# A change to a kernel

A Trainium2 kernel in Tile for eight cores. Each change is traced through the code before it is run; then its result is given, and at the end why.

## The inputs

From the reference program:

~~~python
kernel_name = 'mk_conv_preact_d1_conv_nhwc768_r2_8650c2'
_drawn_inputs = setup_float32
def setup_float32(seed: int=0):
    np.random.seed(seed)
    _w = jnp.asarray
    def _rec_inputs():
        import jax
        import jax.numpy as jnp
        _gk = jax.random.key(0)
        x = -0.0002221 + 1 * jax.random.normal(jax.random.fold_in(_gk, 1), (8, 32, 32, 384), jnp.float32)
        return x
    x = _rec_inputs()
    def _L0_conv_setup():
        import jax, jax.numpy as jnp
        import numpy as np
        DIM = 384
        NUM_BLOCKS = 4
        BLOCK = DIM // NUM_BLOCKS
        SCALE = 0.02
        def _block_mul(t, w):
            return jnp.einsum('...bd,bdk->...bk', t, w)
        key = jax.random.key(0)
        ks = jax.random.split(key, 7)
        x = jax.random.normal(ks[0], (8, 32, 32, DIM), dtype=jnp.float32)
        w1 = SCALE * jax.random.normal(ks[1], (2, NUM_BLOCKS, BLOCK, BLOCK), dtype=jnp.float32)
        b1 = SCALE * jax.random.normal(ks[2], (2, NUM_BLOCKS, BLOCK), dtype=jnp.float32)
        w2 = SCALE * jax.random.normal(ks[3], (2, NUM_BLOCKS, BLOCK, BLOCK), dtype=jnp.float32)
        b2 = SCALE * jax.random.normal(ks[4], (2, NUM_BLOCKS, BLOCK), dtype=jnp.float32)
        lim = 1.0 / np.sqrt(DIM)
        bias_w = jax.random.uniform(ks[5], (DIM, DIM), minval=-lim, maxval=lim, dtype=jnp.float32)
        bias_b = jax.random.uniform(ks[6], (DIM,), minval=-lim, maxval=lim, dtype=jnp.float32)
        return {'x': x, 'w1': w1, 'b1': b1, 'w2': w2, 'b2': b2, 'bias_w': bias_w, 'bias_b': bias_b}
    _L0_conv_all = _L0_conv_setup()
    _L0_conv_in = {k: v for k, v in _L0_conv_all.items() if k in ('w1', 'b1', 'w2', 'b2', 'bias_w', 'bias_b')}
    del _L0_conv_all
    return {'x': x, 'L0_conv_w1': _L0_conv_in['w1'], 'L0_conv_b1': _L0_conv_in['b1'], 'L0_conv_w2': _L0_conv_in['w2'], 'L0_conv_b2': _L0_conv_in['b2'], 'L0_conv_bias_w': _L0_conv_in['bias_w'], 'L0_conv_bias_b': _L0_conv_in['bias_b']}
def setup_float32(seed=0):
    import zlib
    import numpy as np
    out = dict(_drawn_inputs(seed))
    spreads = {}
    factors = {'L0_conv_b1': 8.0}
    for name, (base, spread) in spreads.items():
        noise = np.random.default_rng([zlib.crc32(name.encode()), seed]).standard_normal(out[name].shape)
        drawn = base * np.exp(spread * noise) if base else spread * noise
        out[name] = jnp.asarray(drawn.astype(out[name].dtype))
    for name, factor in factors.items():
        out[name] = (out[name] * factor).astype(out[name].dtype)
    return out
def setup_inputs():
    return {k: jnp.asarray(v).astype(jnp.bfloat16) for k, v in setup_float32(0).items()}
~~~

## The kernel

This version passes the check below.

~~~python
import numpy as np
import ml_dtypes
from concourse import mybir, bass
from concourse.libnrt import PhysicalAddress, get_dma_mask_from_physical, logical_to_physical_core_id
BF = mybir.dt.bfloat16
F32 = mybir.dt.float32
AF = mybir.ActivationFunctionType
ALU = mybir.AluOpType
def input_shard_spec():
    return {"x": (("core_a", "core_b", "hbm"), None, None, None)}
def _tables():
    th = 2 * np.pi / 32
    n = np.arange(32)
    D = np.zeros((4, 32, 16, 4, 2))
    for h4 in range(4):
        for k in range(16):
            D[h4, :, k, h4, 0] = np.cos(th * k * n)
            D[h4, :, k, h4, 1] = -np.sin(th * k * n)
        D[h4, :, 0, h4, 1] = np.cos(np.pi * n)
    D = D.reshape(128, 128)
    I = np.eye(128)
    C = np.cos(th * np.outer(n, n))
    S = np.sin(th * np.outer(n, n))
    G3 = np.zeros((2, 32, 2, 2, 2, 32))
    for k in range(2):
        G3[k, :, 0, 0, k] = C / 32
        G3[k, :, 0, 1, k] = -S / 32
        G3[k, :, 1, 0, k] = S / 32
        G3[k, :, 1, 1, k] = C / 32
    G32 = np.tile(G3[0][:, :, :, 0].reshape(32, 128), (4, 1))
    G3 = G3.reshape(2, 8, 4, 256).transpose(1, 0, 2, 3)
    G3 = np.tile(G3.reshape(64, 256), (2, 1))
    C5 = C.reshape(32, 4, 2, 4) / 32
    S5 = S.reshape(32, 4, 2, 4) / 32
    HA = np.zeros((2, 2, 32, 2, 2, 4, 2, 2, 4, 2))
    for k in range(2):
        for w in range(2):
            HA[k, w, :, k, 0, :, :, w, :, 0] = C5
            HA[k, w, :, k, 1, :, :, w, :, 0] = -S5
            HA[k, w, :, k, 0, :, :, w, :, 1] = S5
            HA[k, w, :, k, 1, :, :, w, :, 1] = C5
    H0 = HA[:, :, :, 0].copy()
    H0[0, 0, :, :, :, :, 0, :, 1] = 0
    HA = HA.reshape(128, 512)
    H0 = H0.reshape(128, 256)
    H16 = np.zeros((128, 4, 2, 2, 4, 2))
    H16[0:32, :, :, 0, :, 1] = C5
    H16[32:64, :, :, 0, :, 1] = -S5
    H16[65, :, :, 0, :, 0] = 1.0
    H16 = H16.reshape(128, 128)
    W7 = np.zeros((4, 2, 2, 4, 2, 2, 2, 4, 32))
    for p in range(8):
        for kk in range(2):
            kw = 2 * p + kk
            re = (1.0 if kw == 0 else 2.0) * np.cos(th * kw * n)
            im = np.cos(np.pi * n) if kw == 0 else -2.0 * np.sin(th * kw * n)
            for h4 in range(4):
                for e in range(2):
                    W7[p % 4, e, kk, h4, 0, p // 4, e, h4] = re
                    W7[p % 4, e, kk, h4, 1, p // 4, e, h4] = im
    W7 = W7.reshape(128, 512)
    WB = np.zeros((128, 4, 32))
    kw = np.arange(1, 16)[:, None]
    WB[66, 0] = 1.0 + 2.0 * np.cos(th * kw * n).sum(0) + np.cos(np.pi * n)
    WB[67, 0] = -2.0 * np.sin(th * kw * n).sum(0)
    WB = WB.reshape(128, 128)
    CB = np.tile(WB[67:68], (128, 1))
    g = np.arange(96) // 12
    A = (g[:, None] == g[None, :]) / 12288.0
    bf = lambda a: np.ascontiguousarray(a).astype(ml_dtypes.bfloat16)
    return (bf(D), bf(I),
            bf(np.concatenate([G3, G32], 1)),
            bf(np.concatenate([HA, H0, H16, WB, W7, CB], 1)), A.astype(np.float32))
def kernel(tc, ins, outs):
    nc = tc.nc
    x = ins["x"]
    out = outs[0]
    tA, tI, tB, tC, tM = _tables()
    dA = nc.inline_tensor(tA, name="tab_a")
    dI = nc.inline_tensor(tI, name="tab_i")
    dB = nc.inline_tensor(tB, name="tab_b")
    dC = nc.inline_tensor(tC, name="tab_c")
    dM = nc.inline_tensor(tM, name="tab_m")
    xv = x.rearrange("b h w c -> (b h w) c").rearrange("(t p) c -> p t c", p=128)
    ov = out.rearrange("b h w c -> (b h w) c").rearrange("(r t p) c -> r p t c", p=128, r=8)
    E = mybir.EngineType
    with tc.sbuf_pool(name="sb", bufs=1) as pool:
        xs = pool.tile([128, 8, 384], BF, name="xs")
        ta = pool.tile([128, 128], BF, name="ta")
        idt = pool.tile([128, 128], BF, name="idt")
        tb = pool.tile([128, 384], BF, name="tb")
        tcc = pool.tile([128, 1664], BF, name="tcc")
        mm = pool.tile([96, 96], F32, name="mm")
        xsq = pool.tile([128, 8, 384], BF, name="xsq")
        w1c = pool.tile([96, 4, 2, 2, 96], BF, name="w1c")
        w2i = pool.tile([128, 3, 96], BF, name="w2i")
        w2n = pool.tile([96, 2, 4, 96], BF, name="w2n")
        w4 = pool.tile([128, 2, 2, 3, 96], BF, name="w4")
        bwn = pool.tile([128, 3, 384], BF, name="bwn")
        b2c = pool.tile([96, 4], BF, name="b2c")
        b2f = pool.tile([96, 4], F32, name="b2f")
        b2k = pool.tile([96, 4, 128], BF, name="b2k")
        scr = pool.tile([128, 2], F32, name="scr")
        eps = pool.tile([128, 1], F32, name="eps")
        ones = pool.tile([128, 1], BF, name="ones")
        wrm = pool.tile([128, 512], BF, name="wrm")
        T24 = pool.tile([128, 4, 96], BF, name="T24")
        gat = pool.tile([128, 8, 8, 384], BF, name="gat")
        osb = pool.tile([128, 8, 384], BF, name="osb")
        Dm = ta[:]
        Id = idt[:]
        G3 = tb[:, 0:256].rearrange("p (i n) -> p i n", i=2)
        G32 = tb[:, 256:384].rearrange("p (i n) -> p i n", i=2)
        HA = tcc[:, 0:512].rearrange("p (k i t m) -> p k i t m", k=2, i=2, t=4)
        H0 = tcc[:, 512:768].rearrange("p (i t m) -> p i t m", i=2, t=4)
        H16 = tcc[:, 768:896].rearrange("p (t m) -> p t m", t=4)
        WB = tcc[:, 896:1024]
        CB = tcc[0:96, 1536:1664]
        W7 = tcc[:, 1024:1536].rearrange("p (q e m) -> p q e m", q=2, e=2)
        nc.vector.memset(wrm[:], 0.0)
        nc.vector.memset(scr[:], 1.0)
        nc.vector.memset(eps[:], 1e-5)
        nc.vector.memset(ones[:], 1.0)
        nc.gpsimd.memset(T24[:], 0.0)
        Y = pool.tile([97, 4, 1024], BF, name="Y")
        Yz = pool.tile([96, 4, 128], BF, name="Yz")
        Y16 = pool.tile([97, 4, 32], BF, name="Y16")
        Yr = Y[0:96].rearrange("p j (a g w h r) -> p j a g w h r", a=8, g=8, w=2, h=4)
        YW = Y[0:96].rearrange("p j (a g e) -> p (j a) g e", a=8, g=8)
        w1s = pool.tile([97, 4, 2, 192], BF, name="w1s")
        w1, w2, b1, b2 = (ins["L0_conv_" + n] for n in ("w1", "w2", "b1", "b2"))
        w2v = w2.rearrange("r b (i j) k -> (b i) r j k", j=3)
        T24f = T24[:].rearrange("p b k -> p (b k)")
        nc.sync.dma_start(out=xs[:, 0:2], in_=xv[:, 0:2])
        nc.scalar.dma_start(out=ta[:], in_=dA[:, :])
        nc.sync.dma_start(out=xs[:, 2:4], in_=xv[:, 2:4])
        nc.scalar.dma_start(out=xs[:, 4:6], in_=xv[:, 4:6])
        nc.sync.dma_start(out=xs[:, 6:8], in_=xv[:, 6:8])
        nc.sync.dma_start(out=w1c[:, :, 0, 1], in_=w1[1].rearrange("b d k -> d b k"))
        nc.sync.dma_start(out=mm[:], in_=dM[:, :])
        nc.sync.dma_start(out=w1c[:, :, 0, 0], in_=w1[0].rearrange("b d k -> d b k"))
        nc.sync.dma_start(out=idt[:], in_=dI[:, :])
        nc.sync.dma_start(out=w2n[:], in_=w2.rearrange("r b d k -> d r b k"))
        nc.sync.dma_start(out=bwn[:], in_=ins["L0_conv_bias_w"].rearrange("(s p) c -> p s c", p=128))
        for r in range(2):
            nc.sync.dma_start(out=w1s[96:97, :, 0, 96 * r:96 * r + 96], in_=b1[r:r + 1])
        nc.sync.dma_start(out=w4[:, 0, 0], in_=w2v[:, 0])
        nc.sync.dma_start(out=w2i[:], in_=w2v[:, 1])
        nc.sync.dma_start(out=tb[:], in_=dB[:, :])
        nc.sync.dma_start(out=tcc[:], in_=dC[:, :])
        nc.sync.dma_start(out=b2c[:], in_=b2[0].rearrange("b k -> k b"))
        nc.sync.dma_start(out=T24f[67:68], in_=b2[1:2].rearrange("r b k -> r (b k)"))
        nc.sync.dma_start(out=T24f[66:67], in_=b2[0:1].rearrange("r b k -> r (b k)"))
        nc.sync.dma_start(out=T24f[65:66], in_=ins["L0_conv_bias_b"].rearrange("(o c) -> o c", o=1))
        nc.scalar.activation(out=scr[:, 1:2], in_=scr[:, 0:1], func=AF.Sqrt)
        nc.vector.memset(Y[96:97], 0.0)
        nc.vector.memset(Y[96:97].rearrange("p j (a g w h r) -> p j a g w h r", a=8, g=8, w=2, h=4)[:, :, :, 0, :, 0, 0], 32.0)
        nc.vector.memset(Y16[96:97], 0.0)
        nc.vector.memset(Y16[96:97, :, 0:1], 32.0)
        w2T = pool.tile([96, 2, 4, 96], BF, name="w2T")
        bwS = pool.tile([96, 4, 384], BF, name="bwS")
        P = [pool.tile([128, 2, 2, 4, 96], BF, name=f"P{g}") for g in range(2)]
        P4 = pool.tile([128, 2, 96], BF, name="P4")
        R = [pool.tile([128, 3, 2, 4, 32], BF, name=f"R{t}") for t in range(4)]
        R4 = pool.tile([128, 3, 2, 32], BF, name="R4")
        T2 = [pool.tile([128, 2, 2, 4, 96], BF, name=f"T2{g}") for g in range(2)]
        U = [pool.tile([128, 2, 384], BF, name=f"U{t}") for t in range(4)]
        dcs = pool.tile([96, 4, 32], F32, name="dcs")
        st = pool.tile([96, 8], F32, name="st")
        nm32 = pool.tile([96, 4], F32, name="nm32")
        m2 = pool.tile([96, 4], F32, name="m2")
        nv = pool.tile([96, 4], F32, name="nv")
        sd = pool.tile([96, 4], F32, name="sd")
        rs = pool.tile([96, 4], F32, name="rs")
        rs32 = pool.tile([96, 4], F32, name="rs32")
        mms = nc.tensor.matmul
        v, s = nc.vector, nc.scalar
        TT = [(0, 1), (2, 3)]
        with tc.manual_schedule(engines={E.PE, E.Activation, E.DVE, E.Pool}):
            def evac(dst, src, eng):
                if eng == 0:
                    s.copy(out=dst, in_=src)
                else:
                    v.tensor_copy(out=dst, in_=src)
            pA = tc.psum_pool(name="pA", bufs=1)
            p1 = tc.psum_pool(name="p1", bufs=1, side="right")
            pool_of = {"a": pA.__enter__()}
            pp = p1.__enter__()
            turn = {"a": 0, "b": 0}
            def ps(tag):
                turn[tag] ^= 1
                return pool_of[tag].tile([128, 2, 512], F32, name="ps" + tag, tag=f"{tag}{1 - turn[tag]}")
            spt = ps("a")
            sp = spt[:, 0]
            for i in range(5):
                mms(spt[:, 1], wrm[:, 0:128], wrm[:], start=True, stop=True)
            mms(sp[0:96, 0:4], wrm[:, 0:96], wrm[:, 0:4], start=True, stop=False)
            pt = [None] * 8
            def D(t):
                if t == 4:
                    pt4 = ps("a")
                    pt[t] = pt4[:, 0]
                else:
                    pt[t] = pp.tile([128, 512], F32, name="pt", tag=f"pt{(0, 1, 2, 3, 0, 0, 1, 2)[t]}")
                for b in range(4):
                    mms(pt[t][0:96, b * 128:(b + 1) * 128], xs[:, t, 96 * b:96 * b + 96], Dm, start=True, stop=True)
            def sq(t, e):
                if e == 0:
                    s.activation(out=xsq[:, t], in_=xs[:, t], func=AF.Square)
                elif e == 1:
                    v.tensor_tensor(out=xsq[:, t], in0=xs[:, t], in1=xs[:, t], op=ALU.mult)
                else:
                    nc.gpsimd.tensor_tensor(out=xsq[:, t], in0=xs[:, t], in1=xs[:, t], op=ALU.mult)
            def sqm(t, stop=False):
                for b in range(4):
                    mms(sp[0:96, b:b + 1], xsq[:, t, 96 * b:96 * b + 96], ones[:], start=False, stop=(stop and b == 3))
            def dc(t, e):
                evac(dcs[:, :, 4 * t:4 * t + 4], pt[t][0:96].rearrange("p (b n) -> p b n", b=4)[:, :, 0:8:2], e)
            def ev(t, e):
                evac(YW[:, :, t], pt[t][0:96].rearrange("p (a e) -> p a e", e=16), e)
            def ev5(k):
                evac(YW[:, 16 * k:16 * k + 16, 5], pt[5][0:96, 256 * k:256 * k + 256].rearrange("p (a e) -> p a e", e=16), 0)
            def add(t, u, eng):
                eng.tensor_tensor(out=xsq[:, t], in0=xsq[:, t], in1=xsq[:, u], op=ALU.add)
            sq(0, 2)
            sq(1, 1)
            D(0)
            sq(2, 2)
            dc(0, 0)
            ev(0, 0)
            D(1)
            sq(3, 1)
            dc(1, 1)
            ev(1, 1)
            D(2)
            sq(4, 2)
            add(0, 2, nc.gpsimd)
            add(1, 3, v)
            dc(2, 0)
            ev(2, 0)
            D(3)
            sq(5, 1)
            sq(7, 1)
            add(5, 7, v)
            dc(3, 1)
            D(4)
            sq(6, 0)
            dc(4, 0)
            ev(4, 0)
            D(5)
            dc(5, 1)
            D(6)
            D(7)
            dc(6, 0)
            ev(6, 0)
            ev5(0)
            dc(7, 1)
            v.tensor_reduce(out=st[:, 0:4], in_=dcs[:], axis=mybir.AxisListType.X, op=ALU.add)
            turn["a"] = 1
            pw = ps("a")
            for t in (1, 4, 5, 6, 0):
                sqm(t, t == 0)
            mn = pp.tile([128, 512], F32, name="pt", tag="pt1")
            mms(mn[0:96, 0:4], mm[:], st[:, 0:4], start=True, stop=True)
            s.copy(out=st[:, 4:8], in_=sp[0:96, 0:4])
            ev(7, 0)
            ev5(1)
            ev(3, 1)
            v.tensor_scalar(out=nm32[:], in0=mn[0:96, 0:4], scalar1=-32.0, scalar2=None, op0=ALU.mult)
            v.scalar_tensor_tensor(out=m2[:], in0=nm32[:], scalar=-1.0 / 32, in1=mn[0:96, 0:4], op0=ALU.mult, op1=ALU.mult)
            v.tensor_scalar(out=w1c[:, :, 1, 0], in0=w1c[:, :, 0, 1], scalar1=-1.0, scalar2=None, op0=ALU.mult)
            mms(sp[0:96, 12:16], mm[:], st[:, 4:8], start=True, stop=True)
            for r in (1, 0):
                for b in range(4):
                    mms(pw[0:96, r, b * 96:(b + 1) * 96], w2n[:, r, b], Id[0:96, 0:96], start=True, stop=True)
            nc.gpsimd.tensor_copy(out=w1c[:, :, 1, 1], in_=w1c[:, :, 0, 0])
            nc.gpsimd.tensor_copy(out=Yz[:], in_=Y[0:96, :, 1:256:2])
            nc.gpsimd.memset(Yz[:].rearrange("p j (a g w h) -> p j a g w h", a=2, g=8, w=2)[:, :, 0, :, 0, :], 0.0)
            pb = [pp.tile([128, 512], F32, name="pt", tag=f"pt{(3, 1, 2, 0)[b]}") for b in range(4)]
            for b in range(4):
                for sc in range(3):
                    mms(pb[b][0:96, sc * 128:(sc + 1) * 128], bwn[:, sc, 96 * b:96 * b + 96], Id, start=True, stop=True)
            for i in range(2):
                mms(pb[i][:, 384:512], wrm[:, 0:128], wrm[:, 0:128], start=True, stop=True)
            v.tensor_tensor(out=nv[:], in0=sp[0:96, 12:16], in1=m2[:], op=ALU.subtract)
            v.tensor_copy(out=w1s[0:96, 0, :, 0:97:96], in_=w1c[:, 0, :, :, 0])
            s.activation(out=sd[:], in_=nv[:], func=AF.Sqrt, bias=eps[0:96])
            s.copy(out=w2T[:, 1], in_=pw[0:96, 1, 0:384].rearrange("p (b k) -> p b k", b=4))
            s.copy(out=w2T[:, 0], in_=pw[0:96, 0, 0:384].rearrange("p (b k) -> p b k", b=4))
            v.reciprocal(out=rs[:], in_=sd[:])
            for b in range(4):
                o, i = w1s[0:96, b].rearrange("p i k -> p (i k)"), w1c[:, b].rearrange("p i r k -> p (i r k)")
                v.tensor_scalar(out=o, in0=i, scalar1=rs[:, b:b + 1], scalar2=None, op0=ALU.mult)
                if b == 0:
                    v.tensor_scalar(out=rs32[:], in0=rs[:], scalar1=1.0 / 32, scalar2=None, op0=ALU.mult)
            for b in (0, 3, 1, 2):
                if b == 3:
                    v.tensor_scalar(out=bwS[:, b], in0=pb[b][0:96, 0:384], scalar1=rs32[:, b:b + 1], scalar2=None,
                                    op0=ALU.mult)
                else:
                    s.mul(out=bwS[:, b], in_=pb[b][0:96, 0:384], mul=rs32[:, b:b + 1])
            p1.__exit__(None, None, None)
            p2 = tc.psum_pool(name="p2", bufs=1, side="right")
            pool_of["b"] = p2.__enter__()
            for b in range(4):
                nc.gpsimd.tensor_scalar(out=Yr[:, b, 0, :, 0, :, 0], in0=Yr[:, b, 0, :, 0, :, 0], scalar1=nm32[:, b:b + 1],
                                        scalar2=None, op0=ALU.add)
            nc.gpsimd.tensor_copy(out=Y16[0:96].rearrange("p j (g h) -> p j g h", g=8), in_=Yr[:, :, 0, :, 0, :, 1])
            nc.gpsimd.tensor_scalar(out=w4[:, 1, 0], in0=w2i[:], scalar1=-1.0, scalar2=None, op0=ALU.mult)
            nc.gpsimd.tensor_copy(out=b2f[:], in_=b2c[:])
            for b in range(4):
                nc.gpsimd.tensor_scalar(out=b2k[:, b], in0=CB, scalar1=b2f[:, b:b + 1], scalar2=None, op0=ALU.mult)
            def W2(pr, r, js):
                for i, j in enumerate(js):
                    for b in range(4):
                        mms(pr[32 * b:32 * b + 32, i, 384:480], w2T[:, r[i], b, j:j + 94:3], w2n[:, 1, b],
                            start=True, stop=True)
            def S2(g):
                pr = [ps("ab"[g]), ps("ab"[g])]
                if g == 0:
                    W2(pr[0], (1, 1), (0, 1))
                else:
                    W2(pr[0], (0, 0), (0, 1))
                    W2(pr[1], (0, 1), (2, 2))
                for b in range(4):
                    for i, t in reversed(list(enumerate(TT[g]))):
                        o = pr[b // 2][:, b % 2, 192 * i:192 * i + 192]
                        mms(o, Y[:, b, 256 * t:256 * t + 256:2], w1s[:, b, 0], start=True, stop=False)
                        mms(o, Yz[:, b] if t == 0 else Y[0:96, b, 256 * t + 1:256 * t + 256:2], w1s[0:96, b, 1],
                            start=False, stop=True)
                    if g == 0 and b == 3:
                        for r in range(2):
                            for c in range(4):
                                lo, hi = 32 * c, 32 * c + 32
                                mms(pr[1][lo:hi, r, 384:480], Y16[:, c], w1s[:, c, 0, 96 * r:96 * r + 96], start=True, stop=True,
                                    tile_position=(0, lo))
                    if b % 2:
                        k = b // 2
                        evac(P[g][:, :, :, 2 * k:2 * k + 2].rearrange("p t r b k -> p b (t r) k"),
                             pr[k][:, :, 0:384].rearrange("p b (a k) -> p b a k", a=4), k)
                if g == 0:
                    evac(P4[:], pr[1][:, :, 384:480], 1)
                    s.mul(out=w4[:, 1, 1, 0:2], in_=pr[0][:, :, 384:480], mul=-1.0)
                    nc.gpsimd.tensor_tensor(out=w4[:, 1, 1, 0:2], in0=w4[:, 1, 1, 0:2], in1=w4[:, 0, 0, 0:2], op=ALU.add)
                else:
                    s.copy(out=w4[:, 0, 1, 0:2], in_=pr[0][:, :, 384:480])
                    v.tensor_copy(out=w4[:, 0, 1, 2], in_=pr[1][:, 0, 384:480])
                    v.scalar_tensor_tensor(out=w4[:, 1, 1, 2], in0=pr[1][:, 1, 384:480], scalar=-1.0, in1=w4[:, 0, 0, 2],
                                           op0=ALU.mult, op1=ALU.add)
            def S3(g):
                pr = [ps("ab"[g]), ps("ab"[g])]
                if g == 1:
                    for j in range(3):
                        for ri in range(2):
                            for b in range(4):
                                lo, hi = 32 * b, 32 * b + 32
                                o = pr[0][lo:hi, j // 2, 384 + 64 * (j % 2):448 + 64 * (j % 2)]
                                mms(o, P4[lo:hi, ri, j:j + 94:3],
                                    G32[lo:hi, ri],
                                    start=(ri == 0), stop=(ri == 1), tile_position=(lo, lo))
                for i in range(2):
                    for j in range(3):
                        for ri in range(2):
                            for k in range(2):
                                lo, hi = 64 * k, 64 * k + 64
                                mms(pr[i][:, k, j * 128:(j + 1) * 128],
                                    P[g][lo:hi, i, ri].rearrange("p b k -> p (b k)")[:, j:j + 382:3], G3[lo:hi, ri],
                                    start=(ri == 0), stop=(ri == 1), tile_position=(lo, 0))
                if g == 1:
                    s.activation(out=R4[:, 0:2].rearrange("p j r n -> p (j r n)"), in_=pr[0][:, 0, 384:512], func=AF.Relu)
                    s.activation(out=R4[:, 2].rearrange("p r n -> p (r n)"), in_=pr[0][:, 1, 384:448], func=AF.Relu)
                for i, t in enumerate(TT[g]):
                    src = pr[i][:, :, 0:384].rearrange("p k (a n) -> p k a n", a=6)
                    dst = R[t][:].rearrange("p j r (k w) n -> p k (j r) (w n)", k=2)
                    if i == 0:
                        s.activation(out=dst, in_=src, func=AF.Relu)
                    else:
                        v.tensor_scalar(out=dst, in0=src, scalar1=0.0, scalar2=None, op0=ALU.max)
            def S4(g):
                pr = [ps("ab"[g]), ps("ab"[g])]
                for i, t in enumerate(TT[g]):
                    for j in range(3):
                        for ri in range(2):
                            for b in range(4):
                                lo, hi = 32 * b, 32 * b + 32
                                mms(pr[b // 2][:, b % 2, 192 * i:192 * i + 192], R[t][lo:hi, j, ri].rearrange("p g k -> p (g k)"),
                                    w4[lo:hi, ri, :, j], start=(j == 0 and ri == 0), stop=(j == 2 and ri == 1),
                                    tile_position=(lo, 0))
                for k in range(2):
                    evac(T2[g][:, :, :, 2 * k:2 * k + 2].rearrange("p t r b k -> p b (t r) k"),
                         pr[k][:, :, 0:384].rearrange("p b (a k) -> p b a k", a=4), k)
            S2(0)
            S2(1)
            S3(0)
            S3(1)
            S4(0)
            S4(1)
            pA.__exit__(None, None, None)
            p3 = tc.psum_pool(name="p3", bufs=1)
            pu = p3.__enter__()
            p2.__exit__(None, None, None)
            p4 = tc.psum_pool(name="p4", bufs=1, side="right")
            po_pool = p4.__enter__()
            up = {}
            def bias(TP, q):
                u = up[TP, q] = pu.tile([128, 512], F32, name="pu", tag=f"u{2 * (TP % 2) + q}")
                for b in range(4):
                    for i in range(4):
                        o = 128 * (4 * q + i) + 32 * TP
                        mms(u[32 * i:32 * i + 32, 0:384], Y[0:96, b, o:o + 32], bwS[:, b], start=(b == 0), stop=False,
                            tile_position=(0, 32 * i))
            def S4k():
                k4 = [pu.tile([128, 512], F32, name="pu", tag=f"u{2 + b}") for b in range(2)]
                k4 += [po_pool.tile([128, 512], F32, name="po", tag=f"o{2 + b}") for b in range(2)]
                for j in range(3):
                    for ri in range(2):
                        for r in range(2):
                            for b in range(4):
                                lo, hi = 32 * b, 32 * b + 32
                                mms(k4[b][32 * r:32 * r + 32, 0:96], R4[lo:hi, j, ri], w4[lo:hi, ri, r, j],
                                    start=(j == 0 and ri == 0), stop=(j == 2 and ri == 1), tile_position=(lo, 32 * r))
                s.copy(out=T24[0:64, 0], in_=k4[0][0:64, 0:96])
                s.copy(out=T24[0:64, 1], in_=k4[1][0:64, 0:96])
                v.tensor_copy(out=T24[0:64, 2], in_=k4[2][0:64, 0:96])
                v.tensor_copy(out=T24[0:64, 3], in_=k4[3][0:64, 0:96])
            def S5(TP, q):
                u = up[TP, q]
                for ri in range(2):
                    for i in range(4):
                        p = 4 * q + i
                        t, k = p // 2, p % 2
                        g = 0 if t in TT[0] else 1
                        mms(u[32 * i:32 * i + 32, 0:384], H0[:, ri, TP] if p == 0 else HA[:, k, ri, TP],
                            T2[g][:, TT[g].index(t), ri].rearrange("p b k -> p (b k)"),
                            start=False, stop=(ri == 1 and p > 0), tile_position=(0, 32 * i))
                if q == 0:
                    mms(u[0:32, 0:384], H16[:, TP], T24f, start=False, stop=True, tile_position=(0, 0))
                evac(U[TP][:, q], u[:, 0:384], q)
            def S7(TP):
                po = [po_pool.tile([128, 512], F32, name="po", tag=f"o{2 * (TP % 2) + e}") for e in range(2)]
                if TP == 0:
                    mms(po[0][:, 0:384], WB, T24f, start=True, stop=False)
                    for b in range(4):
                        mms(po[0][:, 96 * b:96 * b + 96], b2k[:, b], w2n[:, 1, b], start=False, stop=False)
                for q, e in ((1, 0), (0, 0), (1, 1), (0, 1)):
                    mms(po[e][:, 0:384], W7[:, q, e], U[TP][:, q], start=(q == 1 and TP + e > 0), stop=(q == 0))
                    if q == 0:
                        v.tensor_tensor(out=osb[:, 2 * TP + e], in0=po[e][:, 0:384], in1=xs[:, 2 * TP + e, 0:384], op=ALU.add)
            bias(0, 1)
            bias(0, 0)
            S4k()
            S5(0, 1)
            S5(0, 0)
            for TP in range(4):
                if 0 < TP < 3:
                    bias(TP + 1, 1)
                S7(TP)
                if TP < 3:
                    if TP == 0:
                        bias(1, 1)
                    S5(TP + 1, 1)
                    bias(TP + 1, 0)
                    S5(TP + 1, 0)
            p3.__exit__(None, None, None)
            p4.__exit__(None, None, None)
        with tc.collective(replica_groups=[list(range(8))], shared_outs=[gat[:]], sems=8) as cc:
            for arm in tc.SwitchCoreId([E.Pool, E.SP]):
                rank = arm.logical % 8
                node = arm.node_id_4
                phys = lambda lg: logical_to_physical_core_id(lg, node, trn_type="TRN2")
                root = phys(arm.logical - rank)
                if rank:
                    dst = PhysicalAddress.from_phys(root, node_id=node)
                    mask = get_dma_mask_from_physical(arm.pa.phys, root)
                    for T in range(8):
                        cc.remote_dma(gat[:, T, rank], osb[:, T], remote_sem=cc.sems[T],
                                      pid=dst.pnc, routing_id=dst.rid, dma_engine_mask=mask)
                else:
                    cc.wait_entry_barrier(synchronizes=[gat[:]])
                    inc = sum(bin(get_dma_mask_from_physical(phys(arm.logical + r), root)).count("1") for r in range(1, 8))
                    for T in range(8):
                        nc.sync.dma_start(out=ov[0][:, T], in_=osb[:, T])
                        if T % 2:
                            for T1 in (T - 1, T):
                                cc.wait_inc(cc.sems[T1], inc, acquire=[gat[:, T1]])
                                nc.sync.dma_start(out=ov[1:8, :, T1].rearrange("r p c -> p r c"), in_=gat[:, T1, 1:8])
~~~

## The check

Each version is built for the chip and then run in the instruction-level simulator with its race detector on. The run must end, and the outputs must be finite and agree with the reference within bounds. A version can fail by a data race, a semaphore race, a deadlock, NaN or inf, wrong values, a read of memory that it has not written, or a refusal by the build. The simulator fills memory that was never written with NaN and refuses most reads of bytes that still belong to an earlier tile. Tile gives a tile its slot at its first write; tiles of one tag take their slots in the order in which the code first writes them, while other ready work may be reordered; a deadlock over slots is found when the kernel is built. The race detector takes semaphore waits and drains, with what follows from them, as order. Queue order serves between TensorE's matmuls and transposes, except in the row-tile case below; on another engine it does not order a compute instruction's write after an earlier compute instruction's read, whatever the distance. It also counts as data races, when nothing orders them, two engines on one PSUM bank and 32-partition quadrant, reads included; two matmuls from different row tiles of one tiling mode into one bank and quadrant; and two Pool instructions in which different Q7 cores both read or both write the same 16 partitions, the cores being counted from each operand's start partition. A wait on an engine's compute instruction covers its earlier compute instructions. Most reads of SBUF or PSUM bytes last written under another tensor's name are refused, padding included.

## Change 1, to the kernel above

~~~diff
--- before.py
+++ after.py
@@ -175,7 +175,7 @@
         rs32 = pool.tile([96, 4], F32, name="rs32")
         mms = nc.tensor.matmul
         v, s = nc.vector, nc.scalar
-        TT = [(0, 1), (2, 3)]
+        TT = [(2, 3), (0, 1)]
         with tc.manual_schedule(engines={E.PE, E.Activation, E.DVE, E.Pool}):
             def evac(dst, src, eng):
                 if eng == 0:
@@ -233,7 +233,6 @@
             dc(1, 1)
             ev(1, 1)
             D(2)
-            sq(4, 2)
             add(0, 2, nc.gpsimd)
             add(1, 3, v)
             dc(2, 0)
@@ -241,6 +240,7 @@
             D(3)
             sq(5, 1)
             sq(7, 1)
+            sq(4, 1)
             add(5, 7, v)
             dc(3, 1)
             D(4)
@@ -250,32 +250,30 @@
             D(5)
             dc(5, 1)
             D(6)
+            sqm(1)
             D(7)
             dc(6, 0)
+            dc(7, 0)
             ev(6, 0)
-            ev5(0)
-            dc(7, 1)
             v.tensor_reduce(out=st[:, 0:4], in_=dcs[:], axis=mybir.AxisListType.X, op=ALU.add)
             turn["a"] = 1
             pw = ps("a")
-            for t in (1, 4, 5, 6, 0):
-                sqm(t, t == 0)
+            for t in (0, 6, 4, 5):
+                sqm(t, t == 5)
             mn = pp.tile([128, 512], F32, name="pt", tag="pt1")
             mms(mn[0:96, 0:4], mm[:], st[:, 0:4], start=True, stop=True)
             s.copy(out=st[:, 4:8], in_=sp[0:96, 0:4])
-            ev(7, 0)
-            ev5(1)
+            ev5(0)
             ev(3, 1)
             v.tensor_scalar(out=nm32[:], in0=mn[0:96, 0:4], scalar1=-32.0, scalar2=None, op0=ALU.mult)
-            v.scalar_tensor_tensor(out=m2[:], in0=nm32[:], scalar=-1.0 / 32, in1=mn[0:96, 0:4], op0=ALU.mult, op1=ALU.mult)
+            s.activation(out=m2[:], in_=mn[0:96, 0:4], func=AF.Square)
+            ev5(1)
             v.tensor_scalar(out=w1c[:, :, 1, 0], in0=w1c[:, :, 0, 1], scalar1=-1.0, scalar2=None, op0=ALU.mult)
             mms(sp[0:96, 12:16], mm[:], st[:, 4:8], start=True, stop=True)
             for r in (1, 0):
                 for b in range(4):
                     mms(pw[0:96, r, b * 96:(b + 1) * 96], w2n[:, r, b], Id[0:96, 0:96], start=True, stop=True)
             nc.gpsimd.tensor_copy(out=w1c[:, :, 1, 1], in_=w1c[:, :, 0, 0])
-            nc.gpsimd.tensor_copy(out=Yz[:], in_=Y[0:96, :, 1:256:2])
-            nc.gpsimd.memset(Yz[:].rearrange("p j (a g w h) -> p j a g w h", a=2, g=8, w=2)[:, :, 0, :, 0, :], 0.0)
             pb = [pp.tile([128, 512], F32, name="pt", tag=f"pt{(3, 1, 2, 0)[b]}") for b in range(4)]
             for b in range(4):
                 for sc in range(3):
@@ -285,12 +283,17 @@
             v.tensor_tensor(out=nv[:], in0=sp[0:96, 12:16], in1=m2[:], op=ALU.subtract)
             v.tensor_copy(out=w1s[0:96, 0, :, 0:97:96], in_=w1c[:, 0, :, :, 0])
             s.activation(out=sd[:], in_=nv[:], func=AF.Sqrt, bias=eps[0:96])
+            ev(7, 0)
+            nc.gpsimd.tensor_copy(out=Y16[0:96].rearrange("p j (g h) -> p j g h", g=8), in_=Yr[:, :, 0, :, 0, :, 1])
+            nc.gpsimd.tensor_copy(out=Yz[:], in_=Y[0:96, :, 1:256:2])
+            nc.gpsimd.memset(Yz[:].rearrange("p j (a g w h) -> p j a g w h", a=2, g=8, w=2)[:, :, 0, :, 0, :], 0.0)
             s.copy(out=w2T[:, 1], in_=pw[0:96, 1, 0:384].rearrange("p (b k) -> p b k", b=4))
             s.copy(out=w2T[:, 0], in_=pw[0:96, 0, 0:384].rearrange("p (b k) -> p b k", b=4))
             v.reciprocal(out=rs[:], in_=sd[:])
             for b in range(4):
-                o, i = w1s[0:96, b].rearrange("p i k -> p (i k)"), w1c[:, b].rearrange("p i r k -> p (i r k)")
-                v.tensor_scalar(out=o, in0=i, scalar1=rs[:, b:b + 1], scalar2=None, op0=ALU.mult)
+                for i in range(2) if b == 0 else (slice(0, 2),):
+                    o = w1s[0:96, b, i].rearrange("p i (r k) -> p i r k" if b else "p (r k) -> p r k", r=2)
+                    v.tensor_scalar(out=o, in0=w1c[:, b, i], scalar1=rs[:, b:b + 1], scalar2=None, op0=ALU.mult)
                 if b == 0:
                     v.tensor_scalar(out=rs32[:], in0=rs[:], scalar1=1.0 / 32, scalar2=None, op0=ALU.mult)
             for b in (0, 3, 1, 2):
@@ -305,7 +308,6 @@
             for b in range(4):
                 nc.gpsimd.tensor_scalar(out=Yr[:, b, 0, :, 0, :, 0], in0=Yr[:, b, 0, :, 0, :, 0], scalar1=nm32[:, b:b + 1],
                                         scalar2=None, op0=ALU.add)
-            nc.gpsimd.tensor_copy(out=Y16[0:96].rearrange("p j (g h) -> p j g h", g=8), in_=Yr[:, :, 0, :, 0, :, 1])
             nc.gpsimd.tensor_scalar(out=w4[:, 1, 0], in0=w2i[:], scalar1=-1.0, scalar2=None, op0=ALU.mult)
             nc.gpsimd.tensor_copy(out=b2f[:], in_=b2c[:])
             for b in range(4):
@@ -317,9 +319,7 @@
                             start=True, stop=True)
             def S2(g):
                 pr = [ps("ab"[g]), ps("ab"[g])]
-                if g == 0:
-                    W2(pr[0], (1, 1), (0, 1))
-                else:
+                if g == 1:
                     W2(pr[0], (0, 0), (0, 1))
                     W2(pr[1], (0, 1), (2, 2))
                 for b in range(4):
@@ -334,6 +334,8 @@
                                 lo, hi = 32 * c, 32 * c + 32
                                 mms(pr[1][lo:hi, r, 384:480], Y16[:, c], w1s[:, c, 0, 96 * r:96 * r + 96], start=True, stop=True,
                                     tile_position=(0, lo))
+                    if g == 0 and b == 1:
+                        W2(pr[0], (1, 1), (0, 1))
                     if b % 2:
                         k = b // 2
                         evac(P[g][:, :, :, 2 * k:2 * k + 2].rearrange("p t r b k -> p b (t r) k"),
~~~

### Trace

1. The hunks, in order.
 - `TT` swapped: S2/S3/S4 group 0 takes t=2,3 and group 1 takes t=0,1.
 - `sq(4, 2)` on Pool becomes `sq(4, 1)` on DVE.
 - `sqm(1)` moves ahead of `D(7)`; the rest run in order 0, 6, 4, 5, with stop on 5.
 - `dc(7)` moves to ACT. `ev5(0)`, `ev5(1)` and `ev(7, 0)` move later, the last past the `pb` matmuls (tag pt2).
 - `m2` becomes an ACT Square of `mn` (tag pt1).
 - The Yz copy, its memset and the Y16 copy are placed after `ev(7, 0)`.
 - The w1s scaling uses new shapes, split in two for b=0.
 - `W2(pr[0], (1, 1), (0, 1))` moves behind the b=1 matmuls.

2. Group swap: is any use of g tied to a fixed t? In S2, `Yz[:, b] if t == 0` tests t itself. P[g] is written per g and read by `P[g][lo:hi, i, ri]`, with i the position in TT[g]. S3 writes `R[t]`; S4 reads `R[t]` and writes T2[g] at position i. S5 computes `g = 0 if t in TT[0] else 1` and `TT[g].index(t)`. For p=0: t=0, g=1, index 0. For p=5: t=2, g=0, index 0. For p=7: t=3, g=0, index 1. Each matches what S4 wrote. P4 is made in S2(0) from Y16 and used in S3(1), independent of t; R4 likewise.

3. Does S2(0) use data that are now written later? It reads Y columns 512 to 1023, w1s, and Y16 at b=3. The mean correction touches only a=0, columns 0 to 127, read by S2(1) with t=0 and by `bias`; both come after it in code, so Tile draws the dependency. W4 parts needed by S4(0) all come from S2(0), S2(1) and Pool before S4(0). This closes.

4. The square sums. Tiles 2, 3 and 7 are folded into 0, 1 and 5, so the set to sum is 0, 1, 4, 5, 6. The new calls are 1, then 0, 6, 4, 5: complete, once each. The group opens with `mms(sp[0:96, 0:4], wrm..., start=True, stop=False)`, and nothing else starts in that bank in between: D(7) goes to pt2, pw to a1. The last b of t=5 carries the stop. `sqm(1)` needs add(1, 3) on DVE, which precedes everything there that waits on D(3) or later, so no cycle arises. The DVE version of sq(4) is an ordinary two-input multiply with both inputs from partition 0.

5. The mean and m2. Before, m2 = (-32·mn)(-1/32)·mn = mn²; now Square(mn) = mn². The operand is fp32 PSUM, legal for ScalarE, output fp32 SBUF. Can DVE reading mn for nm32 and ACT reading it for m2 collide? The Trainium skill's PSUM page counts read against read on one bank and quadrant as a collision. Both reads are of one tile, and Tile serialises same-bank accesses of two engines within a tensor, as with dc(5) on DVE and ev5 on ACT. Square was already used on ACT in sq(6, 0).

6. Slots: `ev(7, 0)` now reads pt[7] after the code has written pb[2] under tag pt2. Is this a deadlock or a clobbered tile? A slot is given at first write, and a tile's release depends on all its accessors, so pb[2] waits for ev(7). By engine order:
 - PE: D(6), sqm(1), D(7), the other sqm calls, mn, sp[12:16], pw, pb[0], pb[1], then pb[2] blocks on pt2.
 - ACT: dc6, dc7, ev6, st copy, ev5(0), m2, ev5(1), sd, ev(7).
 - sd needs nv; nv on DVE needs sp[12:16] and m2. The sp[12:16] matmul precedes pb[2] on PE; m2 precedes sd on ACT.
 - DVE before nv: reduce, ev(3), nm32, the w1c negation; none reads pb.
 So ev(7) issues while PE is blocked, and pb[2] then proceeds. No instruction before ev(7) on ACT waits for pb[2] or anything behind it. There is no cycle, and pb[2] cannot overwrite pt7 early.

7. The other slots. mn (pt1) waits for dc6 and ev6, both before the st copy on ACT. pb[0] (pt3) waits for dc3 and ev3, pb[1] (pt1) for nm32 and m2, pb[3] (pt0) for dc5, ev5(0) and ev5(1), all issued independently of pb. pw takes a1 after dc4 and ev4: `turn["a"] = 1` makes the next toggle 0, hence tag a1. S2(0) takes a0, released by nv, then a1, released by the w2T copies. Both precede PE's need without depending on it.

8. Y16 and Yz content. Y16 copies `Yr[:, :, 0, :, 0, :, 1]`, all g from 0 to 7. The writers ev 0, 1, 2, 4, 6, ev5 twice, ev3 and ev7 all stand before it in code. The nm32 add touches r=0 only, so moving Y16 before it leaves values the same. Yz copies odd columns 1 to 255 for all g, after ev(7), and the memset follows it. Rows 96 of Y and Y16 come from earlier memsets. All these Pool operands start at partition 0, so the Q7 core split agrees.

9. The w1s shapes. The loop header reads as `(range(2)) if b == 0 else (slice(0, 2),)`. For b=0: out `w1s[0:96, 0, i]` [96,192] viewed [96,2,96]; in `w1c[:, 0, i]` [96,2,96]. For b=1 to 3: out [96,2,192] viewed [96,2,2,96]; in [96,2,2,96]. Every element of the old flat 384 is written, in the same order. The earlier copy into four b=0 columns is overwritten by the scaling, with Tile's dependency between them.

10. W2 moved. It writes pr[0] partitions 32b, columns 384 to 480 of both banks, with start=True, which clears bits of the banks that hold the b=0 and b=1 outputs. Could those lose an accumulation? At b=1 all four main groups of pr[0] have had their stop matmul, and per the skill's PSUM page only bits are cleared, not data; matmuls complete in order. The evacuation k=0 is traced after W2, so it waits for it, and the `s.mul` into w4 follows. Contractions of 96 and 97 both start at row 0, so no differing row tiles arise. w2T is written on ACT before p1 closes, so its wait is also satisfied.

11. Weighing. No lost writer, stale operand, illegal shape or cycle was found. The riskiest access is ev(7, 0) reading pt[7] after pb[2] is written in code on the same slot; the release that depends on every accessor, together with sd depending only on matmuls ahead of pb[2], closes it. The forecast is a pass, with the remaining doubt on that slot order in the build.

Verdict before the run: it passes the check (chance of passing: 80 in 100).

### Result

The version passed the check.

## Why change 1 passed

A near version read memory that it had not written, or went out of bounds:

~~~text
concourse.bass_interp.WorkerFailure: Worker process crashed during simulation: 1 (exit code 1), 2 (exit code 1), 3 (exit code 1), 4 (exit code 1), 5 (exit code 1), 6 (exit code 1), 7 (exit code 1), 8 (exit code 1)
Worker 1 raised RuntimeError: Attempt to read data for sbuf tensor Y_124 (id: 28) accessed memory that's partially uninitialized
(The other workers' errors are in this exception's `raised`, and on stderr.)
~~~

From that version to this one:

~~~diff
--- before.py
+++ after.py
@@ -275,7 +275,4 @@
                     mms(pw[0:96, r, b * 96:(b + 1) * 96], w2n[:, r, b], Id[0:96, 0:96], start=True, stop=True)
             nc.gpsimd.tensor_copy(out=w1c[:, :, 1, 1], in_=w1c[:, :, 0, 0])
-            nc.gpsimd.tensor_copy(out=Y16[0:96].rearrange("p j (g h) -> p j g h", g=8), in_=Yr[:, :, 0, :, 0, :, 1])
-            nc.gpsimd.tensor_copy(out=Yz[:], in_=Y[0:96, :, 1:256:2])
-            nc.gpsimd.memset(Yz[:].rearrange("p j (a g w h) -> p j a g w h", a=2, g=8, w=2)[:, :, 0, :, 0, :], 0.0)
             pb = [pp.tile([128, 512], F32, name="pt", tag=f"pt{(3, 1, 2, 0)[b]}") for b in range(4)]
             for b in range(4):
@@ -288,4 +285,7 @@
             s.activation(out=sd[:], in_=nv[:], func=AF.Sqrt, bias=eps[0:96])
             ev(7, 0)
+            nc.gpsimd.tensor_copy(out=Y16[0:96].rearrange("p j (g h) -> p j g h", g=8), in_=Yr[:, :, 0, :, 0, :, 1])
+            nc.gpsimd.tensor_copy(out=Yz[:], in_=Y[0:96, :, 1:256:2])
+            nc.gpsimd.memset(Yz[:].rearrange("p j (a g w h) -> p j a g w h", a=2, g=8, w=2)[:, :, 0, :, 0, :], 0.0)
             s.copy(out=w2T[:, 1], in_=pw[0:96, 1, 0:384].rearrange("p (b k) -> p b k", b=4))
             s.copy(out=w2T[:, 0], in_=pw[0:96, 0, 0:384].rearrange("p (b k) -> p b k", b=4))
@@ -293,5 +293,6 @@
             for b in range(4):
                 for i in range(2) if b == 0 else (slice(0, 2),):
-                    v.tensor_scalar(out=w1s[0:96, b, i].rearrange("p i (r k) -> p i r k", r=2) if b else w1s[0:96, b, i].rearrange("p (r k) -> p r k", r=2), in0=w1c[:, b, i], scalar1=rs[:, b:b + 1], scalar2=None, op0=ALU.mult)
+                    o = w1s[0:96, b, i].rearrange("p i (r k) -> p i r k" if b else "p (r k) -> p r k", r=2)
+                    v.tensor_scalar(out=o, in0=w1c[:, b, i], scalar1=rs[:, b:b + 1], scalar2=None, op0=ALU.mult)
                 if b == 0:
                     v.tensor_scalar(out=rs32[:], in0=rs[:], scalar1=1.0 / 32, scalar2=None, op0=ALU.mult)
~~~

The change most easily breaks at `ev(7, 0)`, which now stands after `s.activation(out=sd[:], ...)`. It writes `YW[:, :, 7]`, the last of the eight slices g of `Y[0:96]`. The copies into `Y16` and `Yz` read every g, so they must stand after it in code, because Tile draws a read-after-write edge only from a write already traced.

In the near version both copies stood before the `pb` tiles, above `ev(7, 0)`. At that place slice 7 had no writer yet, so Pool read bytes still holding NaN; the message names `Y_124`, "partially uninitialized". It does not say which of the two copies raised it; likely `Y16`, the first in the code. In this version both copies and the memset follow `ev(7, 0)`, and by then evs 0, 1, 2, 4 and 6, both halves of `ev5` and `ev(3, 1)` have also been traced. The other lines that differ only write the same `w1s` scaling with `o` named.

The late `ev(7, 0)` also reads `pt[7]` after the code has written `pb[2]` under tag pt2. The matmul into `pb[2]` waits for that read, and ACT reaches the read through `nv` and `sd`, whose matmul into `sp[0:96, 12:16]` precedes `pb` on TensorE, so no cycle forms. The check refuses most reads of memory that was not written, these Pool copies' included, and the message reports such a read.

The trace in hindsight. Step 8 decided it: it lists the writers of all g and places `ev7` before the Y16 and Yz copies, which is exactly what the near version lacked. Step 6 closed the slot question on pt2 with the order of TensorE and ACT; the result settles that doubt, since the build found no deadlock. Step 10's moved `W2` is settled for the simulator too; on a chip it is not run. Recounted: tiles 2, 3 and 7 folded, five sums 0, 1, 4, 5, 6; p=5 gives t=2, p=7 gives t=3; 384 elements of `w1s` per b. Step 3 is false in one detail: `w4[:, 0, 0]`, which S4(0) also reads, comes from neither S2 nor Pool but from `nc.sync.dma_start(out=w4[:, 0, 0], in_=w2v[:, 0])`. That load stands far earlier in code, so the step's conclusion holds.

To carry over. When an evacuation that fills one slice of a tile is moved later, check that every copy reading all slices still stands after it in code, and that the PSUM slot it reads is released without waiting on work behind the next tile of that tag.
